# A change to a kernel

A Trainium2 kernel in Tile for eight cores. Each change is traced through the code before it is run; then its result is given, and at the end why.

## The inputs

From the reference program:

~~~python
kernel_name = 'mk_xattn_seq_d1_seqx_r4_5ea32c'
_drawn_inputs = setup_float32
def setup_float32(seed: int=0):
    np.random.seed(seed)
    _w = jnp.asarray
    def _rec_inputs():
        import jax
        import jax.numpy as jnp
        _rk = jax.random.key(0)
        x = -0.000125 + 0.9999 * jax.random.normal(jax.random.fold_in(_rk, 1), (32, 128, 1024), jnp.float32)
        _lenS = 128 - jax.random.randint(jax.random.fold_in(_rk, 7), (32,), 0, max(1, 128 // 4) + 1, jnp.int32)
        _lenS2 = 128 - jax.random.randint(jax.random.fold_in(_rk, 8), (32,), 0, max(1, 128 // 4) + 1, jnp.int32)
        _ctx_4096P = jax.random.normal(jax.random.fold_in(_rk, 11), (32, 16, 1024), jnp.float32)
        _ctx_4096c = jax.random.dirichlet(jax.random.fold_in(_rk, 511), 0.3 * jnp.ones((16,), jnp.float32), (32, 128))
        _ctx_4096t = jnp.einsum('bsk,bkd->bsd', _ctx_4096c, _ctx_4096P)
        _ctx_4096t = _ctx_4096t * jax.lax.rsqrt(jnp.mean(jnp.square(_ctx_4096t)) + 1e-12) * 0.953939
        ctx_4096 = -1.52775e-05 + 0.999936 * (_ctx_4096t + 0.3 * jax.random.normal(jax.random.fold_in(_rk, 611), (32, 128, 1024), jnp.float32))
        return (x, ctx_4096)
    x, ctx_4096 = _rec_inputs()
    def _L0_xattn_setup():
        import jax, jax.numpy as jnp
        import numpy as np
        NUM_HEADS = 8
        EPS = 1e-05
        def _conv1x1(W, b, t):
            return jnp.einsum('oc,bcl->bol', W, t) + b[None, :, None]
        key = jax.random.key(0)
        ks = jax.random.split(key, 12)
        B, C, E, L = (16, 128, 128, 1024)
        s = lambda k, shape, sc=1.0: jax.random.normal(k, shape, dtype=jnp.float32) * sc
        return {'x': s(ks[0], (B, E, L)), 'y': s(ks[1], (B, C, L)), 'Wq': s(ks[2], (E, C), 0.02), 'bq': jnp.zeros((E,), jnp.float32), 'Wk': s(ks[3], (E, C), 0.02), 'bk': jnp.zeros((E,), jnp.float32), 'Wv': s(ks[4], (E, E), 0.02), 'bv': jnp.zeros((E,), jnp.float32), 'Wo': s(ks[5], (E, E), 0.02), 'bo': jnp.zeros((E,), jnp.float32), 'gn_w': jnp.ones((E,), jnp.float32), 'gn_b': jnp.zeros((E,), jnp.float32)}
    _L0_xattn_all = _L0_xattn_setup()
    _L0_xattn_in = {k: v for k, v in _L0_xattn_all.items() if k in ('Wq', 'bq', 'Wk', 'bk', 'Wv', 'bv', 'Wo', 'bo', 'gn_w', 'gn_b')}
    del _L0_xattn_all
    return {'x': x, 'ctx_4096': ctx_4096, 'L0_xattn_Wq': _L0_xattn_in['Wq'], 'L0_xattn_bq': _L0_xattn_in['bq'], 'L0_xattn_Wk': _L0_xattn_in['Wk'], 'L0_xattn_bk': _L0_xattn_in['bk'], 'L0_xattn_Wv': _L0_xattn_in['Wv'], 'L0_xattn_bv': _L0_xattn_in['bv'], 'L0_xattn_Wo': _L0_xattn_in['Wo'], 'L0_xattn_bo': _L0_xattn_in['bo'], 'L0_xattn_gn_w': _L0_xattn_in['gn_w'], 'L0_xattn_gn_b': _L0_xattn_in['gn_b']}
def setup_float32(seed=0):
    import zlib
    import numpy as np
    out = dict(_drawn_inputs(seed))
    spreads = {'L0_xattn_bq': (0.0, 0.575),
     'L0_xattn_bk': (0.0, 0.575),
     'L0_xattn_bv': (0.0, 0.678),
     'L0_xattn_bo': (0.0, 0.1),
     'L0_xattn_gn_w': (1.0, 0.2),
     'L0_xattn_gn_b': (0.0, 0.1)}
    factors = {'ctx_4096': 4.089, 'L0_xattn_Wq': 2.903, 'L0_xattn_Wk': 2.724}
    for name, (base, spread) in spreads.items():
        noise = np.random.default_rng([zlib.crc32(name.encode()), seed]).standard_normal(out[name].shape)
        drawn = base * np.exp(spread * noise) if base else spread * noise
        out[name] = jnp.asarray(drawn.astype(out[name].dtype))
    for name, factor in factors.items():
        out[name] = (out[name] * factor).astype(out[name].dtype)
    return out
def setup_inputs():
    return {k: jnp.asarray(v).astype(jnp.bfloat16) for k, v in setup_float32(0).items()}
~~~

## The kernel

This version passes the check below.

~~~python
import ml_dtypes
import numpy as np
import concourse.bass as bass
import concourse.tile as tile
from concourse import mybir
from concourse.libnrt import PhysicalAddress
from concourse.replica_groups import logical_to_physical_core_id, get_dma_mask_from_physical
ALL = ("core_a", "core_b", "hbm")
FP = mybir.dt.float32
BF = mybir.dt.bfloat16
ALU = mybir.AluOpType
ACTF = mybir.ActivationFunctionType
ENG = mybir.EngineType
NB = 4
L = 1024
E = 128
EPS = 1e-5
ALLC, LO, HI = (0, L), (0, L // 2), (L // 2, L)
PIECES = [
    [[(0, LO)], [(0, HI)], [(1, LO)], [(1, HI), (2, LO)], [(2, HI), (4, LO)], [(4, HI), (6, LO)], [(3, LO), (5, LO)], [(3, HI), (6, HI)], [(5, HI)], [(7, LO)], [(7, HI)]],
    [[(0, ALLC)], [(1, LO), (1, HI)], [(2, LO), (2, HI)], [(4, LO), (4, HI)], [(5, ALLC), (6, ALLC)], [(3, ALLC)], [(7, ALLC)]],
    [[(0, ALLC)], [(1, ALLC)], [(4, ALLC), (2, ALLC)], [(5, ALLC), (6, ALLC)], [(3, ALLC)], [(7, ALLC)]],
    [[(0, ALLC)], [(1, ALLC)], [(4, ALLC), (2, ALLC)], [(5, ALLC), (6, ALLC)], [(3, ALLC)], [(7, ALLC)]],
]
DELAY = {6: 1, 5: 2, 3: 2, 7: 3}
def input_shard_spec():
    return {"x": (ALL, None, None), "ctx_4096": (ALL, None, None)}
def kernel(tc, ins, outs):
    nc = tc.nc
    x, y = ins["x"], ins["ctx_4096"]
    w = {k: ins["L0_xattn_" + k][:] for k in ("Wq", "bq", "Wk", "bk", "Wv", "bv", "Wo", "bo", "gn_w", "gn_b")}
    out = outs[0]
    PE, DVE, ACT = nc.tensor, nc.vector, nc.scalar
    head = np.arange(E) // 16
    table = np.where(head[:, None] == head[None, :], 0.0, -1e30)
    table = nc.inline_tensor(table.astype(ml_dtypes.bfloat16), name="head_mask")
    with (
        tc.sbuf_pool(name="const", bufs=1) as cp,
        tc.sbuf_pool(name="data", bufs=1) as dp,
        tc.sbuf_pool(name="work", bufs=2) as wp,
        tc.psum_pool(name="ps", bufs=1) as pp,
    ):
        first = dp.tile([E, 7 * L], BF, name="first")
        halves = [h for g in PIECES[0] for h in g if h[0]]
        at = {h: i * L // 2 for i, h in enumerate(halves)}
        rest = {(r, j): dp.tile([E, L], BF, name=f"land{r}_{j}") for r in range(1, 8) for j in range(1, NB)}
        def land(r, j, c):
            return rest[r, j][:, c[0] : c[1]] if j else first[:, at[r, c] : at[r, c] + L // 2]
        ob = [dp.tile([E, L], BF, name=f"ob{j}") for j in range(NB)]
        xs = [dp.tile([E, L], BF, name=f"x{j}") for j in range(NB)]
        ys = [[dp.tile([E, 512], BF, name=f"y{j}_{h}") for h in range(2)] for j in range(NB)]
        def load_y(eng, j, h):
            eng.dma_start(out=ys[j][h][:], in_=y[j][:, h * 512 : (h + 1) * 512])
        diff = cp.tile([E, E], mybir.dt.int32, name="diff")
        nc.gpsimd.iota(diff[:], pattern=[[1, E]], base=0, channel_multiplier=-1)
        ident = cp.tile([E, E], BF, name="ident")
        mask = cp.tile([E, E], BF, name="mask")
        wraw = {k: cp.tile([E, E], BF, name=k) for k in ("Wq", "Wk", "Wv", "Wo")}
        bbc = cp.tile([E, 2, E], BF, name="bbc")
        bqb, bkb = bbc[:, 0, :], bbc[:, 1, :]
        cols = cp.tile([E, 4], BF, name="cols")
        bv, bo, gnw, gnb = (cols[:, i : i + 1] for i in range(4))
        def load_col(i, k):
            nc.sync.dma_start(out=cols[:, i : i + 1], in_=w[k][:, None])
        load_y(nc.sync, 0, 0)
        load_y(nc.sync, 0, 1)
        nc.sync.dma_start(out=wraw["Wk"][:], in_=w["Wk"])
        nc.sync.dma_start(out=xs[0][:], in_=x[0])
        nc.gpsimd.dma_start(out=bkb, in_=w["bk"].partition_broadcast(E))
        nc.gpsimd.dma_start(out=bqb, in_=w["bq"].partition_broadcast(E))
        nc.gpsimd.dma_start(out=mask[:], in_=table[:])
        for k in ("Wq", "Wv", "Wo"):
            nc.sync.dma_start(out=wraw[k][:], in_=w[k])
        load_y(nc.sync, 1, 0)
        load_y(nc.sync, 1, 1)
        load_col(0, "bv")
        load_col(1, "bo")
        nc.sync.dma_start(out=xs[1][:], in_=x[1])
        load_col(2, "gn_w")
        load_col(3, "gn_b")
        for j in range(2, NB):
            for h in range(2):
                load_y(nc.sync, j, h)
            nc.sync.dma_start(out=xs[j][:], in_=x[j])
        ACT.preload_act_table_set("natural_log_exp_and_others")
        pid = nc.sync.partition_id()
        zero = nc.const_aps.tensor(0.0, [E, 1], FP).bitcast(BF)[:, 0:1]
        DVE.tensor_scalar(ident[:], diff[:], 0, None, ALU.is_equal)
        avg = cp.tile([E, E], FP, name="avg")
        DVE.memset(avg[:], 1.0 / (E * L))
        xT = [cp.tile([E, 8, 130], BF, name=f"xT{i}") for i in range(2)]
        yT = [cp.tile([E, 8, 130], BF, name=f"yT{i}") for i in range(2)]
        for t in yT + xT:
            DVE.memset(t[:, :, 128:129], 1.0)
            DVE.memset(t[:, :, 129:130], 2.0)
        idle = cp.tile([E, 128], BF, name="idle")
        wqT = cp.tile([E, E], FP, name="wqT")
        wkT = cp.tile([E, E], FP, name="wkT")
        wvT = cp.tile([E, E], BF, name="wvT")
        wv2T = cp.tile([E, E], BF, name="wv2T")
        woT = cp.tile([E, E], BF, name="woT")
        lbq = cp.tile([E, 1], FP, name="lbq")
        mask0 = cp.tile([E, E], FP, name="mask0")
        lb = [cp.tile([E, 2], BF, name=f"lb{i}") for i in range(2)]
        B = [{} for _ in range(NB)]
        def wtr(k, o, tag, eng):
            tp = pp.tile([E, E], BF, tag=tag, name="tp")
            PE.transpose(tp[:], wraw[k][:], ident[:])
            B[0]["tr"] = tp
            if eng is ACT:
                ACT.copy(o[:], tp[:])
        def mask1():
            DVE.tensor_tensor_reduce(mask0[:], bqb, ident[:], float(L), 0.0, ALU.mult, ALU.add, lbq[:])
        def mask2():
            DVE.scalar_tensor_tensor(mask0[:], bkb, lbq[:], mask[:], ALU.mult, ALU.add)
        def tr(j, k, ts, tag):
            if tag == "t8":
                if k not in B[j]:
                    B[j][k] = pp.tile([E, 8, E], BF, tag="t", bufs=2, name=k + "p")
                ps = B[j][k, ts] = B[j][k][:, ts[0] : ts[-1] + 1, :]
            else:
                ps = B[j][k, ts] = pp.tile([E, len(ts), E], BF, tag=tag, bufs=2 if tag == "t" else 1, name=k + "p")
            for i, t in enumerate(ts):
                src = ys[j][t // 4][:, (t % 4) * 128 : (t % 4 + 1) * 128] if k == "y" else xs[j][:, t * 128 : (t + 1) * 128]
                PE.transpose(ps[:, i, :], src, ident[:])
        def trev(j, k, ts, on_act):
            o = (yT if k == "y" else xT)[j % 2][:, ts[0] : ts[-1] + 1, 0:128]
            if k in B[j]:
                i = B[j][k][:, ts[0] : ts[-1] + 1, :]
            else:
                i = B[j][k, ts][:]
            ACT.copy(o, i) if on_act else DVE.tensor_copy(o, i)
        def gram(j, k, ts=range(8)):
            first = "g" + k not in B[j]
            if first:
                B[j]["g" + k] = pp.tile([E, 400], FP, tag="g" + k, name="g" + k)
                B[j]["n" + k] = 0
            s = (yT if k == "y" else xT)[j % 2]
            for t in ts:
                B[j]["n" + k] += 1
                PE.matmul(
                    B[j]["g" + k][:, 0:130], s[:, t, 0:128], s[:, t, :],
                    start=B[j]["n" + k] == 1, stop=B[j]["n" + k] == 8, skip_group_check=True,
                )
        def gyev(j):
            g = B[j]["gys"] = wp.tile([E, 130], FP, name="gys")
            DVE.tensor_copy(g[:], B[j]["gy"][:, 0:130])
        def kt(j):
            PE.matmul(B[j]["gy"][:, 136:264], B[j]["gys"][:, 0:128], wkT[:], start=True, stop=True, skip_group_check=True)
        def bqs(j, eng):
            b = B[j]["bs"] = wp.tile([E, E], FP, name="bs")
            t = B[j]["gys"][:, 128:129]
            if eng is ACT:
                ACT.activation(b[:], bqb, ACTF.Copy, scale=t)
            else:
                eng.tensor_scalar(b[:], bqb, t, None, ALU.mult)
        def ktev(j):
            t = B[j]["ts"] = wp.tile([E, E], FP, name="tks")
            DVE.scalar_tensor_tensor(t[:], bkb, B[j]["gys"][:, 128:129], B[j]["gy"][:, 136:264], ALU.mult, ALU.add)
        def scores0(j):
            sp = B[j]["sp"] = pp.tile([E, E], FP, tag="S", name="sp")
            PE.matmul(sp[:], B[j]["bs"][:], wkT[:], start=True, stop=False)
        def scores1(j):
            PE.matmul(B[j]["sp"][:], wqT[:], B[j]["ts"][:], start=False, stop=True)
        def rowmax(j):
            ms = B[j]["ms"] = wp.tile([E, E], FP, name="ms")
            nmax = B[j]["nmax"] = wp.tile([E, 1], FP, name="nmax")
            DVE.tensor_tensor_reduce(ms[:], B[j]["sp"][:], mask0[:], -1.0 / float(E) ** 0.5, 3e38, ALU.add, ALU.min, nmax[:])
        def expo(j):
            ex = B[j]["ex"] = wp.tile([E, E], BF, name="ex")
            den = B[j]["den"] = wp.tile([E, 1], FP, name="den")
            ACT.activation(ex[:], B[j]["ms"][:], ACTF.Exp, bias=B[j]["nmax"][:], scale=-1.0, accum_out=den[:])
        def won_(j):
            won = B[j]["won"] = wp.tile([E, E], BF, name="won")
            rden = wp.tile([E, 1], FP, name="rden")
            DVE.reciprocal(rden[:], B[j]["den"][:])
            DVE.tensor_scalar(won[:], woT[:], rden[:], None, ALU.mult)
        def gxev(j, on_act=True):
            g = B[j]["gxs"] = wp.tile([E, 130], BF, name="gxs")
            i = B[j]["gx"][:, 0:130]
            ACT.copy(g[:], i) if on_act else DVE.tensor_copy(g[:], i)
        def gdiag(j):
            gd = wp.tile([E, E], FP, name="gd")
            dg = B[j]["dg"] = wp.tile([E, 1], FP, name="dg")
            DVE.tensor_tensor_reduce(gd[:], B[j]["gx"][:, 0:128], ident[:], 1.0, EPS * L, ALU.mult, ALU.add, dg[:])
        def gxv(j):
            g = B[j]["gxv"] = pp.tile([E, E], FP, tag="gy", name="gxv")
            PE.matmul(g[:], B[j]["gxs"][:, 0:128], wvT[:], start=True, stop=True)
        def gxvev(j):
            g = B[j]["gxvs"] = wp.tile([E, E], BF, name="gxvs")
            ACT.copy(g[:], B[j]["gxv"][:])
        def gvv(j):
            g = B[j]["gvv"] = pp.tile([E, 130], FP, tag="gy", name="gvv")
            PE.matmul(g[:, 0:128], wvT[:], B[j]["gxvs"][:], start=True, stop=True, skip_group_check=True)
            PE.matmul(g[:, 128:130], wvT[:], B[j]["gxs"][:, 128:130], start=True, stop=True, skip_group_check=True)
        def gvvev(j):
            g = B[j]["gvs"] = wp.tile([E, 130], BF, name="gvs")
            DVE.tensor_copy(g[:], B[j]["gvv"][:])
        def cs_pre(j):
            c = pp.tile([E, 8], FP, tag="gx", name="cs")
            B[j]["cs"], B[j]["e2"] = c[:, 0:2], c[:, 4:5]
            w = B[j]["vp"][:, 128:129]
            PE.matmul(c[:, 0:2], ident[:], lb[0][:, 0:2], start=True, stop=False, skip_group_check=True)
            PE.matmul(c[:, 1:2], ident[:], B[j]["gxs"][:, 128:129], start=False, stop=False, skip_group_check=True)
            PE.matmul(w, ident[:], lb[0][:, 1:2], start=False, stop=False, skip_group_check=True)
            PE.matmul(w, ident[:], B[j]["gxs"][:, 129:130], start=False, stop=False, skip_group_check=True)
        def vpre(j):
            g = B[j]["gxs"]
            vp = B[j]["vp"] = pp.tile([E, 129], FP, tag="V", name="vp")
            PE.matmul(vp[:, 0:128], wv2T[:], g[:, 0:128], start=True, stop=False, skip_group_check=True)
        def xcols(j, h):
            return xs[j][:].rearrange("p (q h c) -> h p q c", q=2, h=2)[h]
        def resid(j, hs=(0, 1)):
            B[j].setdefault("op", {})
            for h in hs:
                op = pp.tile([E, 2, 256], FP, tag=f"op{h}", name=f"op{h}")
                PE.matmul(op[:], ident[:], xcols(j, h), start=True, stop=False, skip_group_check=True)
                B[j]["op"][h] = op
        def p1(j):
            p = B[j]["p1"] = pp.tile([E, E], FP, tag="S", name="p1")
            PE.matmul(p[:], B[j]["ex"][:], B[j]["won"][:], start=True, stop=True)
        def p1ev(j):
            p1s = B[j]["p1s"] = wp.tile([E, 129], BF, name="p1s")
            ACT.copy(p1s[:, 0:128], B[j]["p1"][:])
        def stat0(j):
            cs, g, vp, p1s = B[j]["cs"], B[j]["gvs"], B[j]["vp"], B[j]["p1s"][:, 0:128]
            PE.matmul(cs, p1s, lb[1][:], start=False, stop=False, skip_group_check=True)
            PE.matmul(cs[:, 1:2], p1s, g[:, 128:129], start=False, stop=True, skip_group_check=True)
            PE.matmul(vp[:, 128:129], p1s, lb[1][:, 1:2], start=False, stop=False, skip_group_check=True)
            PE.matmul(vp[:, 128:129], p1s, g[:, 129:130], start=False, stop=True, skip_group_check=True)
            PE.matmul(vp[:, 0:128], g[:, 0:128], p1s, start=False, stop=True, skip_group_check=True)
            m = B[j]["mp"] = pp.tile([E, E], FP, tag="S", name="mp")
            PE.matmul(m[:], wraw["Wv"][:], p1s, start=True, stop=True)
        def mev(j):
            mt = B[j]["mt"] = wp.tile([E, E], BF, name="mt")
            ACT.copy(mt[:], B[j]["mp"][:])
        def mx(j, h):
            PE.matmul(B[j]["op"][h][:], B[j]["mt"][:], xcols(j, h), start=False, stop=True, skip_group_check=True)
        def sums1(j):
            cs = B[j]["cs"]
            st = B[j]["st"] = wp.tile([E, 3], FP, name="st")
            ACT.copy(B[j]["p1s"][:, 128:129], cs[:, 0:1])
            ACT.copy(st[:, 0:2], cs[:, 0:2])
            ACT.mul(st[:, 2:3], cs[:, 1:2], -1.0)
        def sums2(j):
            vm = wp.tile([E, 129], FP, name="vm")
            tt = B[j]["tt"] = wp.tile([E, 1], FP, name="tt")
            DVE.tensor_tensor_reduce(vm[:], B[j]["vp"][:], B[j]["p1s"][:], 1.0, B[j]["dg"][:], ALU.mult, ALU.add, tt[:])
        def total1(j):
            t = B[j]["tot"] = pp.tile([E, 3], FP, tag="S" if j else "t", bufs=1 if j else 2, name="tot")
            PE.matmul(t[:], avg[:], B[j]["st"][:], start=True, stop=True)
        def total2(j):
            PE.matmul(B[j]["e2"], avg[:], B[j]["tt"][:], start=True, stop=True, skip_group_check=True)
        def nmean2(j):
            v2 = B[j]["v2"] = wp.tile([E, 1], FP, name="v2")
            mean, nmean = (B[j]["tot"][:, i : i + 1] for i in (1, 2))
            DVE.tensor_scalar(v2[:], nmean, mean, None, ALU.mult)
        def affine1(j):
            c, mean, v2 = B[j]["st"][:, 0:1], B[j]["tot"][:, 1:2], B[j]["v2"]
            ln, rstd, cmw = (wp.tile([E, 1], FP, name=n) for n in ("ln", "rstd", "cmw"))
            DVE.scalar_tensor_tensor(cmw[:], c, mean, gnw, ALU.subtract, ALU.mult)
            ACT.activation(ln[:], B[j]["e2"], ACTF.Ln, bias=v2[:])
            ACT.activation(rstd[:], ln[:], ACTF.Exp, scale=-0.5)
            B[j]["rstd"], B[j]["cmw"] = rstd, cmw
        def affine2(j):
            sc, bi = (wp.tile([E, 1], FP, name=n) for n in ("sc", "bi"))
            DVE.tensor_tensor(sc[:], B[j]["rstd"][:], gnw, ALU.mult)
            DVE.scalar_tensor_tensor(bi[:], B[j]["cmw"][:], B[j]["rstd"][:], gnb, ALU.mult, ALU.add)
            B[j]["sc"], B[j]["bi"] = sc, bi
        def apply(j, a, b):
            op, sc, bi = B[j]["op"], B[j]["sc"], B[j]["bi"]
            o = ob[j][:].rearrange("p (q h c) -> h p q c", q=2, h=2)
            ACT.activation(o[0][:, a:b], op[0][:, a:b], ACTF.Identity, bias=bi[:], scale=sc[:])
            DVE.tensor_scalar(o[1][:, a:b], op[1][:, a:b], sc[:], bi[:], ALU.mult, ALU.add)
        groups = [list(range(8))]
        with tc.collective(
            replica_groups=groups, shared_outs=[first[:], *(t[:] for t in rest.values())], sems=sum(g[0][0] > 0 for p in PIECES for g in p)
        ) as cc:
            sems = iter(cc.sems)
            sem = {}
            marks = []
            for j, p in enumerate(PIECES):
                for g in p:
                    if g[0][0]:
                        sg = next(sems)
                        sem.update({(r, j, c): sg for r, c in g})
            def send(j):
                for arm in tc.SwitchCoreId([ENG.Pool]):
                    rank = arm.logical % 8
                    root = logical_to_physical_core_id(arm.logical - rank, arm.node_id_4)
                    pa = PhysicalAddress.from_phys(root, node_id=arm.node_id_4)
                    def count(r):
                        src = logical_to_physical_core_id(arm.logical + r, arm.node_id_4)
                        return get_dma_mask_from_physical(src, root).bit_count()
                    if rank == 0:
                        if j == 0:
                            cc.wait_entry_barrier(synchronizes=[first[:], *(t[:] for t in rest.values())])
                        for g in PIECES[j]:
                            if g[0][0]:
                                mark = cc.wait_inc(
                                    sem[g[0][0], j, g[0][1]],
                                    sum(count(r) for r, _ in g),
                                    acquire=[land(r, j, c) for r, c in g],
                                )
                                marks.append(mark)
                    for _ in range(DELAY.get(rank, 0)):
                        nc.gpsimd.tensor_copy(idle[:], ob[j][:, 704:832])
                    for r, (a, b) in (p for g in PIECES[j] for p in g):
                        if rank and r == rank:
                            mark = cc.remote_dma(
                                land(rank, j, (a, b)),
                                ob[j][:, a:b],
                                remote_sem=sem[rank, j, (a, b)],
                                pid=pa.pnc,
                                routing_id=pa.rid,
                                dma_engine_mask=get_dma_mask_from_physical(int(arm) % 128, root),
                            )
                            marks.append(mark)
            with tc.manual_schedule(engines={ENG.PE, ENG.DVE, ENG.Activation, ENG.Pool}):
                wm = pp.tile([E, 512], FP, tag="V", name="wm")
                def warm(n, cols):
                    for _ in range(n):
                        PE.matmul(wm[:, 0:cols], zero.to_broadcast([E, E]), zero.to_broadcast([E, cols]), start=True, stop=True)
                A, Z = (0, 1, 2, 3), (4, 5, 6, 7)
                C = [(0, 1), (2, 3), (4, 5), (6, 7)]
                warm(20, 128)
                for i, tag in enumerate(("t", "V", "t", "gx")):
                    tr(0, "y", C[i], tag)
                    trev(0, "y", C[i], i % 2 == 1)
                wtr("Wk", wkT, "op0", ACT)
                for q in C:
                    gram(0, "y", q)
                tr(0, "x", A, "t")
                gyev(0)
                mask1()
                bqs(0, ACT)
                wtr("Wq", wqT, "gx", ACT)
                wtr("Wv", wvT, "V", ACT)
                kt(0)
                trev(0, "x", A, False)
                scores0(0)
                tr(0, "x", C[2], "t")
                tr(0, "x", C[3], "t")
                ktev(0)
                mask2()
                gram(0, "x", A)
                scores1(0)
                trev(0, "x", C[3], True)
                trev(0, "x", C[2], False)
                nc.gpsimd.tensor_scalar(wv2T[:], wvT[:], 2.0, None, ALU.mult)
                for i, b in enumerate((bo, bv)):
                    nc.gpsimd.tensor_scalar(lb[i][:, 1:2], b, float(L), None, ALU.mult)
                    nc.gpsimd.tensor_copy(lb[i][:, 0:1], b)
                gram(0, "x", Z)
                wtr("Wo", woT, "op0", None)
                rowmax(0)
                gxev(0, False)
                DVE.tensor_copy(woT[:], B[0]["tr"][:])
                tr(1, "y", A, "t8")
                tr(1, "y", Z, "t8")
                gxv(0)
                resid(0, (1, 0))
                expo(0)
                gxvev(0)
                trev(1, "y", A, True)
                won_(0)
                gdiag(0)
                tr(1, "x", (0,), "t8")
                gvv(0)
                p1(0)
                gvvev(0)
                p1ev(0)
                vpre(0)
                cs_pre(0)
                tr(1, "x", (1, 2, 3), "t8")
                tr(1, "x", (4, 5, 6), "t8")
                trev(1, "y", Z, False)
                stat0(0)
                sums1(0)
                sums2(0)
                mev(0)
                trev(1, "x", A, True)
                gram(1, "y", range(6))
                total1(0)
                gram(1, "y", (6, 7))
                total2(0)
                tr(1, "x", (7,), "t8")
                nmean2(0)
                gyev(1)
                affine1(0)
                trev(1, "x", Z, True)
                mx(0, 0)
                bqs(1, nc.gpsimd)
                kt(1)
                mx(0, 1)
                scores0(1)
                affine2(0)
                ktev(1)
                apply(0, 0, 1)
                scores1(1)
                gram(1, "x")
                apply(0, 1, 2)
                rowmax(1)
                expo(1)
                gxev(1, False)
                send(0)
                for j in range(1, NB):
                    n = j + 1 if j + 1 < NB else None
                    if n:
                        tr(n, "y", Z, "t")
                        tr(n, "y", A, "t")
                    gxv(j)
                    resid(j)
                    gdiag(j)
                    gxvev(j)
                    won_(j)
                    gvv(j)
                    p1(j)
                    if n:
                        trev(n, "y", Z, False)
                        trev(n, "y", A, True)
                    gvvev(j)
                    p1ev(j)
                    vpre(j)
                    cs_pre(j)
                    if n:
                        tr(n, "x", A, "t")
                    stat0(j)
                    sums1(j)
                    sums2(j)
                    mev(j)
                    if n:
                        trev(n, "x", A, True)
                        gram(n, "y")
                        gyev(n)
                        bqs(n, nc.gpsimd)
                    total1(j)
                    total2(j)
                    nmean2(j)
                    if n:
                        tr(n, "x", Z, "t")
                    affine1(j)
                    if n:
                        trev(n, "x", Z, True)
                    mx(j, 0)
                    if n:
                        kt(n)
                    mx(j, 1)
                    affine2(j)
                    if n:
                        ktev(n)
                        scores0(n)
                        scores1(n)
                        gram(n, "x")
                    if j == 1:
                        apply(j, 0, 1)
                        apply(j, 1, 2)
                    else:
                        apply(j, 0, 2)
                    if n:
                        rowmax(n)
                        expo(n)
                        gxev(n, False)
                    send(j)
        with tc.If(pid == 0):
            for j, p in enumerate(PIECES):
                for g in p:
                    if not j and len(g) == 2:
                        lo, hi = (out[r * NB][:, a:b] for r, (a, b) in g)
                        both = bass.AP(lo.tensor, lo.offset, [[L, E], [hi.offset - lo.offset, 2], [1, L // 2]])
                        src = first[:, at[g[0]] : at[g[0]] + L]
                        nc.sync.dma_start(out=both, in_=src.rearrange("p (k c) -> p k c", k=2))
                        continue
                    for r, (a, b) in g:
                        if r and j:
                            if (a, b) == LO:
                                continue
                            a, b = ALLC
                        src = land(r, j, (a, b)) if r else ob[j][:, a:b]
                        nc.sync.dma_start(out=out[r * NB + j][:, a:b], in_=src)
        seen = nc.sync.nop()
        for mark in marks:
            tc.add_manual_dep(
                seen.ins,
                mark.ins.name,
                mybir.DependencyInfo(mybir.DependencyClass.Sync, mybir.DependencyReason.DATA),
                reason="arrivals",
            )
~~~

## The check

Each version is built for the chip and then run in the instruction-level simulator with its race detector on. The run must end, and the outputs must be finite and agree with the reference within bounds. A version can fail by a data race, a semaphore race, a deadlock, NaN or inf, wrong values, a read of memory that it has not written, or a refusal by the build. The simulator fills memory that was never written with NaN and refuses most reads of bytes that still belong to an earlier tile. Tile gives a tile its slot at its first write; tiles of one tag take their slots in the order in which the code first writes them, while other ready work may be reordered; a deadlock over slots is found when the kernel is built. The race detector takes semaphore waits and drains, with what follows from them, as order. Queue order serves between TensorE's matmuls and transposes, except in the row-tile case below; on another engine it does not order a compute instruction's write after an earlier compute instruction's read, whatever the distance. It also counts as data races, when nothing orders them, two engines on one PSUM bank and 32-partition quadrant, reads included; two matmuls from different row tiles of one tiling mode into one bank and quadrant; and two Pool instructions in which different Q7 cores both read or both write the same 16 partitions, the cores being counted from each operand's start partition. A wait on an engine's compute instruction covers its earlier compute instructions. Most reads of SBUF or PSUM bytes last written under another tensor's name are refused, padding included.

## Change 1, to the kernel above

~~~diff
--- before.py
+++ after.py
@@ -7,6 +7,7 @@
 from concourse.replica_groups import logical_to_physical_core_id, get_dma_mask_from_physical
 ALL = ("core_a", "core_b", "hbm")
 FP = mybir.dt.float32
+FR = mybir.dt.float32r
 BF = mybir.dt.bfloat16
 ALU = mybir.AluOpType
 ACTF = mybir.ActivationFunctionType
@@ -86,16 +87,16 @@
         pid = nc.sync.partition_id()
         zero = nc.const_aps.tensor(0.0, [E, 1], FP).bitcast(BF)[:, 0:1]
         DVE.tensor_scalar(ident[:], diff[:], 0, None, ALU.is_equal)
-        avg = cp.tile([E, E], FP, name="avg")
-        DVE.memset(avg[:], 1.0 / (E * L))
+        avg = cp.tile([E, E], FR, name="avg")
+        DVE.memset(avg[:].bitcast(FP), 1.0 / (E * L))
         xT = [cp.tile([E, 8, 130], BF, name=f"xT{i}") for i in range(2)]
         yT = [cp.tile([E, 8, 130], BF, name=f"yT{i}") for i in range(2)]
         for t in yT + xT:
             DVE.memset(t[:, :, 128:129], 1.0)
             DVE.memset(t[:, :, 129:130], 2.0)
         idle = cp.tile([E, 128], BF, name="idle")
-        wqT = cp.tile([E, E], FP, name="wqT")
-        wkT = cp.tile([E, E], FP, name="wkT")
+        wqT = cp.tile([E, E], FR, name="wqT")
+        wkT = cp.tile([E, E], FR, name="wkT")
         wvT = cp.tile([E, E], BF, name="wvT")
         wv2T = cp.tile([E, E], BF, name="wv2T")
         woT = cp.tile([E, E], BF, name="woT")
@@ -143,20 +144,20 @@
                     start=B[j]["n" + k] == 1, stop=B[j]["n" + k] == 8, skip_group_check=True,
                 )
         def gyev(j):
-            g = B[j]["gys"] = wp.tile([E, 130], FP, name="gys")
+            g = B[j]["gys"] = wp.tile([E, 130], FR, name="gys")
             DVE.tensor_copy(g[:], B[j]["gy"][:, 0:130])
         def kt(j):
             PE.matmul(B[j]["gy"][:, 136:264], B[j]["gys"][:, 0:128], wkT[:], start=True, stop=True, skip_group_check=True)
         def bqs(j, eng):
-            b = B[j]["bs"] = wp.tile([E, E], FP, name="bs")
-            t = B[j]["gys"][:, 128:129]
+            b = B[j]["bs"] = wp.tile([E, E], FR, name="bs")
+            t = B[j]["gys"][:, 128:129].bitcast(FP)
             if eng is ACT:
                 ACT.activation(b[:], bqb, ACTF.Copy, scale=t)
             else:
                 eng.tensor_scalar(b[:], bqb, t, None, ALU.mult)
         def ktev(j):
-            t = B[j]["ts"] = wp.tile([E, E], FP, name="tks")
-            DVE.scalar_tensor_tensor(t[:], bkb, B[j]["gys"][:, 128:129], B[j]["gy"][:, 136:264], ALU.mult, ALU.add)
+            t = B[j]["ts"] = wp.tile([E, E], FR, name="tks")
+            DVE.scalar_tensor_tensor(t[:], bkb, B[j]["gys"][:, 128:129].bitcast(FP), B[j]["gy"][:, 136:264], ALU.mult, ALU.add)
         def scores0(j):
             sp = B[j]["sp"] = pp.tile([E, E], FP, tag="S", name="sp")
             PE.matmul(sp[:], B[j]["bs"][:], wkT[:], start=True, stop=False)
@@ -238,14 +239,15 @@
             PE.matmul(B[j]["op"][h][:], B[j]["mt"][:], xcols(j, h), start=False, stop=True, skip_group_check=True)
         def sums1(j):
             cs = B[j]["cs"]
-            st = B[j]["st"] = wp.tile([E, 3], FP, name="st")
+            st = B[j]["st"] = wp.tile([E, 3], FR, name="st")
             ACT.copy(B[j]["p1s"][:, 128:129], cs[:, 0:1])
             ACT.copy(st[:, 0:2], cs[:, 0:2])
             ACT.mul(st[:, 2:3], cs[:, 1:2], -1.0)
         def sums2(j):
             vm = wp.tile([E, 129], FP, name="vm")
-            tt = B[j]["tt"] = wp.tile([E, 1], FP, name="tt")
-            DVE.tensor_tensor_reduce(vm[:], B[j]["vp"][:], B[j]["p1s"][:], 1.0, B[j]["dg"][:], ALU.mult, ALU.add, tt[:])
+            tt = B[j]["tt"] = wp.tile([E, 1], FR, name="tt")
+            with nc.allow_low_precision(reason="the sum is kept in float32 and rounded once for the matmul"):
+                DVE.tensor_tensor_reduce(vm[:], B[j]["vp"][:], B[j]["p1s"][:], 1.0, B[j]["dg"][:], ALU.mult, ALU.add, tt[:])
         def total1(j):
             t = B[j]["tot"] = pp.tile([E, 3], FP, tag="S" if j else "t", bufs=1 if j else 2, name="tot")
             PE.matmul(t[:], avg[:], B[j]["st"][:], start=True, stop=True)
@@ -256,7 +258,7 @@
             mean, nmean = (B[j]["tot"][:, i : i + 1] for i in (1, 2))
             DVE.tensor_scalar(v2[:], nmean, mean, None, ALU.mult)
         def affine1(j):
-            c, mean, v2 = B[j]["st"][:, 0:1], B[j]["tot"][:, 1:2], B[j]["v2"]
+            c, mean, v2 = B[j]["st"][:, 0:1].bitcast(FP), B[j]["tot"][:, 1:2], B[j]["v2"]
             ln, rstd, cmw = (wp.tile([E, 1], FP, name=n) for n in ("ln", "rstd", "cmw"))
             DVE.scalar_tensor_tensor(cmw[:], c, mean, gnw, ALU.subtract, ALU.mult)
             ACT.activation(ln[:], B[j]["e2"], ACTF.Ln, bias=v2[:])
~~~

### Trace

1. The diff, hunk by hunk.
 - A name `FR = mybir.dt.float32r` is added.
 - `avg` becomes [128,128] FR in pool `const`. Its memset writes through `.bitcast(FP)`.
 - `wqT` and `wkT` become FR, with the same shape and pool.
 - `gys` [128,130], `bs` [128,128] and `tks` [128,128] become FR in pool `work` (bufs=2). The column `gys[:, 128:129]` is read through `.bitcast(FP)` in `bqs` and `ktev`.
 - `st` [128,3] and `tt` [128,1] become FR. The reduce that writes `tt` sits under `allow_low_precision`.
 - `affine1` reads `st[:, 0:1]` through `.bitcast(FP)`.
 - No semaphore, PSUM tag, order of calls or index changes.

2. Space and slots. FR is a 4-byte type like FP: `avg`, `wqT` and `wkT` stay at 512 bytes per partition, `gys` at 520, `bs` and `tks` at 512, `st` at 12 and `tt` at 4. The tags are the same names, so the slots match the earlier version byte for byte. No space term moves.

3. Who writes each FR operand before a matmul reads it?
 - `wkT`: `wtr("Wk", wkT, "op0", ACT)` runs `ACT.copy(o[:], tp[:])`, with output FR. Its source is a bf16 transpose.
 - `wqT`: the same, through tag `gx`.
 - `gys`: `DVE.tensor_copy(g[:], B[j]["gy"][:, 0:130])`, 130 columns, output FR. `kt` reads columns 0 to 127.
 - `bs`: `ACT.activation` for j=0, `nc.gpsimd.tensor_scalar` for j=1, 2, 3. All operands of the Pool form are in SBUF (`bqb`, `gys`, `bs`), so it touches no PSUM.
 - `tks`: `scalar_tensor_tensor` with one PSUM tensor, `gy[:, 136:264]`, and one SBUF tensor, `bkb`. That stays within the limit of one PSUM tensor input.
 - `st`: three columns, `st[:, 0:2]` and `st[:, 2:3]`, both from ACT.
 - `tt`: the accumulator output of the DVE reduce.
 - `avg`: the memset over the FP view.
 Every byte is written under its own tile before the first read. A bitcast view keeps the tile, so the written-name rule is met.

4. Do both operands of each changed matmul agree in type?
 - `kt`: `gys` FR, `wkT` FR.
 - `scores0`: `bs` FR, `wkT` FR.
 - `scores1`: `wqT` FR, `ts` FR.
 - `total1`: `avg` FR, `st` FR.
 - `total2`: `avg` FR, `tt` FR.
 No other matmul reads any of these tiles: `gxv`, `gvv`, `vpre` and `stat0` use bf16 tiles. No mixed pair remains.

5. PSUM bits. The question is whether a float32r matmul changes which bits `start=True` clears. The Trainium skill's PSUM page says float32r matmuls force col_grp, yet clearing follows the quadrants written. Every changed matmul has M=128, so all four quadrants are written in either case. In the `gy` bank, `kt` clears bits after the gram group has reached count 8 and `gyev` has read it. In the `gx` bank, `total2` writes column 4 after the `cs` group has stopped. The accumulation chain `scores0` then `scores1` lies alone in its tile `sp`, which holds the one slot of tag `S` while the chain is open. Nothing is lost here.

6. Order. The queue contents per engine are the same, and the dependencies come from the same tiles. `bqs(0, ACT)` reads the DVE result `gys` across engines, and that access is still recorded on the same tile through the view. `affine1` reads ACT's `st` on DVE in the same way. A shorter matmul duration adds no hazard that those dependencies leave open. Slots by j: `gys` alternates over two slots, j=0 and 2 in one and j=1 and 3 in the other, with releases as before.

7. Values. `avg` holds 1/(128·1024) = 2^-17, a power of two that any rounded mantissa holds exactly. `wqT` and `wkT` hold bf16 values, which have few mantissa bits. Rounding therefore falls on `gys`, `bs`, `tks`, `st` and `tt`. The scores go through `-1.0 / float(E) ** 0.5`, about a division by 11.3, before the exponential. `lnarg = e2 - mean²` takes the rounded `st` and `tt` once each; the variance is not a small difference unless the mean dominates. How many mantissa bits float32r keeps is not stated in the Trainium skill. A moderate rounding shifts scores by a small amount compared with the bf16 rounding of `ex` that follows, unless the scores are very large.

8. Builder checks on low precision. The reduce into `tt` accumulates into an FR output and is covered by `allow_low_precision`. `tensor_tensor_reduce` into `lbq`, `nmax` and `dg` still uses FP. `den` is FP. No other accumulation goes to FR.

9. Operand legality of the float32r matmuls, by shape.
 - `kt`: 128 moving columns into `gy[:, 136:264]`, starting at byte 544.
 - `scores0` and `scores1`: 128 columns.
 - `total1`: `st[:]`, 3 moving columns, into a [128,3] output.
 - `total2`: `tt[:]`, 1 moving column, into `c[:, 4:5]`.
 Under FP the counts 3 and 1 went through the ordinary fp32 path. Under FR they use a separate mode that the hardware drives differently, as the forced col_grp in step 5 shows. Odd column counts are the one shape feature that sets `total1` and `total2` apart from the other three. The Trainium skill does not say whether that mode takes an odd count, so this place does not close.

10. The memset view is a second open place. `avg` is written by an instruction whose output type is FP, and the matmul reads FR. Every other FR operand comes from an instruction with an FR output, which rounds on write. The value is exact, so the number is safe in any case; whether a check of the builder asks for a rounding producer is not shown.

11. Weighing. Races, semaphores, slots, unwritten reads and bits close in steps 2 to 6, and values look tolerable in step 7. What remains is legality at build time: the 3-column and 1-column float32r matmuls in `total1` and `total2` first, the FP-written `avg` second. Either would be met before any run and on every schedule. The forecast is a refusal by the build, held with moderate confidence because the printed lines do not state the rule.

Verdict before the run: the build refuses it (chance of passing: 36 in 100).

### Result

The version passed the check.

## Why change 1 passed

A near version was refused by the build:

~~~text
AssertionError: memset: ap has dtype dt.float32r, which MEMSET cannot write (the compiler back end fails NEFF generation with NCC_IXCG864, an ISA check); memset a float32 bitcast of the access pattern instead, ap.bitcast(dt.float32), which fills it with the constant's float32 bits (a float32r matmul truncates the low 12 mantissa bits of whatever the tile holds)
~~~

From that version to this one:

~~~diff
--- before.py
+++ after.py
@@ -89,5 +89,5 @@
         DVE.tensor_scalar(ident[:], diff[:], 0, None, ALU.is_equal)
         avg = cp.tile([E, E], FR, name="avg")
-        DVE.memset(avg[:], 1.0 / (E * L))
+        DVE.memset(avg[:].bitcast(FP), 1.0 / (E * L))
         xT = [cp.tile([E, 8, 130], BF, name=f"xT{i}") for i in range(2)]
         yT = [cp.tile([E, 8, 130], BF, name=f"yT{i}") for i in range(2)]
@@ -247,5 +247,6 @@
             vm = wp.tile([E, 129], FP, name="vm")
             tt = B[j]["tt"] = wp.tile([E, 1], FR, name="tt")
-            DVE.tensor_tensor_reduce(vm[:], B[j]["vp"][:], B[j]["p1s"][:], 1.0, B[j]["dg"][:], ALU.mult, ALU.add, tt[:])
+            with nc.allow_low_precision(reason="the sum is kept in float32 and rounded once for the matmul"):
+                DVE.tensor_tensor_reduce(vm[:], B[j]["vp"][:], B[j]["p1s"][:], 1.0, B[j]["dg"][:], ALU.mult, ALU.add, tt[:])
         def total1(j):
             t = B[j]["tot"] = pp.tile([E, 3], FP, tag="S" if j else "t", bufs=1 if j else 2, name="tot")
~~~

The change keeps every tile that it retypes at four bytes per element, so slots, tags and order stay as they were. Both operands of each changed matmul become float32r together: `gys` with `wkT`, `bs` with `wkT`, `wqT` with `ts`, `avg` with `st`, `avg` with `tt`. Reads outside the PE go through `.bitcast(FP)`.

The easiest place to break was the fill of `avg`. The near version had `DVE.memset(avg[:], 1.0 / (E * L))`, and the build refused it: MEMSET cannot write float32r. That rule comes from the message. `DVE.memset(avg[:].bitcast(FP), 1.0 / (E * L))` is the form the message names. It says the low 12 mantissa bits are truncated in the matmul; 1/(128·1024) is 2^-17, so nothing is lost there.

The same two versions also differ in `with nc.allow_low_precision(...)` around the reduce into `tt`. The near version's build stopped at the memset, so what a version without that block would do is not run; likely the builder's low-precision check is what it answers.

The pass shows that the 3-column and 1-column matmuls are accepted by the build and the simulator, and that the outputs stay within bounds with the rounded scores and variance. It settles nothing about the chip.

The trace in hindsight. Step 9 went wrong: "Odd column counts are the one shape feature that sets `total1` and `total2` apart", "so this place does not close". A refusal was forecast from a supposed rule. The support offered, the forced col_grp, concerns which array columns an instruction names, and the PSUM page says clearing on silicon follows the quadrants written.

Step 10 asked whether a rounding producer is required for `avg`. The printed line writes through a float32 view of a value with an empty mantissa, so the number was safe, as the step itself said; the message and the pass show the builder's acceptance of that view.

Step 8 correctly tied `allow_low_precision` to `tt`, and step 4's pairing holds. Step 6 says the queue contents per engine are the same; the order of calls is, but the matmuls change type. Step 7 left the size of the rounding open; the message gives the 12 truncated bits, which leave 11 of float32's 23, still finer than bf16.

To carry over. When tiles become float32r, check that each matmul has both operands in that type, that no MEMSET writes the type directly, and that a reduce with a float32r accumulator output is marked as intended, as this version marks it, though no run here shows that the mark is required. Do not forecast a refusal from a shape rule that no page or message states.
